# A change to a kernel

A Trainium2 kernel in raw Bass. Each change is traced through the code before it is run; then its result is given, and at the end why.

## The inputs

From the reference program:

~~~python
kernel_name = 'mk_gnn_preln_d1_gnn_r8_f48694'
_drawn_inputs = setup_inputs
def setup_inputs(seed: int=0):
    np.random.seed(seed)
    _w = jnp.asarray
    def _rec_inputs():
        import jax
        import jax.numpy as jnp
        _gk = jax.random.key(seed)
        x = -0.0003713 + 1 * jax.random.normal(jax.random.fold_in(_gk, 1), (12500, 128), jnp.float32)
        src = jax.random.randint(jax.random.fold_in(_gk, 2), (200000,), 0, 12500, jnp.int32)
        dst = jax.random.randint(jax.random.fold_in(_gk, 3), (200000,), 0, 12500, jnp.int32)
        _o = jnp.argsort(dst, stable=True)
        src = src[_o]
        dst = dst[_o]
        edge_attr_48 = -4.21973e-05 + 0.999841 * jax.random.normal(jax.random.fold_in(_gk, 11), (200000, 48), jnp.float32)
        return (x, src, dst, edge_attr_48)
    x, src, dst, edge_attr_48 = _rec_inputs()
    def _L0_gnn_setup():
        import jax, jax.numpy as jnp
        import numpy as np
        N_NODES = 12500
        N_EDGES = 200000
        NODE_DIM = 128
        EDGE_DIM = 48
        HID = 256
        OUT_DIM = 128
        IN_DIM = NODE_DIM + EDGE_DIM
        key = jax.random.key(seed)
        ks = jax.random.split(key, 10)
        def glorot(k, fan_in, fan_out):
            s = (6.0 / (fan_in + fan_out)) ** 0.5
            return jax.random.uniform(k, (fan_in, fan_out), jnp.float32, -s, s)
        return {'x': jax.random.normal(ks[0], (N_NODES, NODE_DIM), jnp.float32), 'edge_attr': jax.random.normal(ks[1], (N_EDGES, EDGE_DIM), jnp.float32), 'edge_index': jax.random.randint(ks[2], (2, N_EDGES), 0, N_NODES, jnp.int64), 'W1': glorot(ks[3], IN_DIM, HID), 'b1': jnp.zeros((HID,), jnp.float32), 'W2': glorot(ks[4], HID, HID), 'b2': jnp.zeros((HID,), jnp.float32), 'W3': glorot(ks[5], HID, OUT_DIM), 'b3': jnp.zeros((OUT_DIM,), jnp.float32)}
    _L0_gnn_all = _L0_gnn_setup()
    _L0_gnn_in = {k: v for k, v in _L0_gnn_all.items() if k in ('W1', 'b1', 'W2', 'b2', 'W3', 'b3')}
    del _L0_gnn_all
    return {'x': x, 'src': src, 'dst': dst, 'edge_attr_48': edge_attr_48, 'L0_gnn_W1': _L0_gnn_in['W1'], 'L0_gnn_b1': _L0_gnn_in['b1'], 'L0_gnn_W2': _L0_gnn_in['W2'], 'L0_gnn_b2': _L0_gnn_in['b2'], 'L0_gnn_W3': _L0_gnn_in['W3'], 'L0_gnn_b3': _L0_gnn_in['b3']}
def setup_inputs(seed=0):
    import zlib
    import numpy as np
    out = dict(_drawn_inputs(seed))
    spreads = {'L0_gnn_b1': (0.0, 0.273), 'L0_gnn_b2': (0.0, 0.1), 'L0_gnn_b3': (0.0, 0.1)}
    factors = {}
    for name, (base, spread) in spreads.items():
        noise = np.random.default_rng([zlib.crc32(name.encode()), seed]).standard_normal(out[name].shape)
        drawn = base * np.exp(spread * noise) if base else spread * noise
        out[name] = jnp.asarray(drawn.astype(out[name].dtype))
    for name, factor in factors.items():
        out[name] = (out[name] * factor).astype(out[name].dtype)
    return out
~~~

## The kernel

This version passes the check below. Parts that the changes do not touch are left out, as marked.

~~~python
from contextlib import ExitStack
import concourse.bass as bass
from concourse import mybir
ALU = mybir.AluOpType
ACT = mybir.ActivationFunctionType
AX = mybir.AxisListType
F32 = mybir.dt.float32
F32R = mybir.dt.float32r
I32 = mybir.dt.int32
def gnn_kernel(nc, x, dst, edge_attr, W1, b1, W2, b2, W3, b3, out):
    N, D = x.shape
    E, ED = edge_attr.shape
    HID = W1.shape[1]
    P = 128
    M = HID // P
    EPS = 1e-5
    PER = 4
    GROUP = P * PER
    NG = -(-E // GROUP)
    TAIL_P = (E - (NG - 1) * GROUP) // PER
    NPG = GROUP * N // E
    GPT = 14
    HALF = GPT // 2
    TILE = NPG * GPT
    TP = TILE // PER
    NT = -(-N // TILE)
    LAST_P = (N - (NT - 1) * TILE) // PER
    BANK = 512
    OVER = BANK - TILE
    WINDOW = 42
    REACH = (WINDOW - 1) / 2
    EARLY = 3
    SLACK = EARLY * NPG
    ROWS = 4
    FULL_ROWS = NG // P
    LAST_G = NG - FULL_ROWS * P
    FAR = float(1 << 20)
    ROW2 = 64
    MAGIC = 1.5 * 2.0 ** 23
    assert N * GROUP == NPG * E and E % PER == 0 and N % PER == 0
    SLOT = 8
    STAGED = HALF * WINDOW
    SHIFT = EARLY + 1
    NB = NT + 1
    assert EARLY + SHIFT == HALF and NG + SHIFT > NT * GPT and NG + SHIFT <= NT * GPT + HALF
    assert WINDOW <= OVER and FULL_ROWS == ROWS - 1
    LOOP_FIRST, LOOP_END, UNROLL = 4, 20, 4
    XSLOTS = 4
    WARM0, WARM1 = 10, 6
    STEPS = NT + 3
    def groups_of(b, half):
        g0 = b * GPT - SHIFT + half * HALF
        if not isinstance(b, int):
            return g0, 0, HALF, HALF
        at = max(0, -g0)
        n = max(0, min(HALF, NG - g0))
        return g0 + at, at, n, min(n, max(at, NG - 1 - g0))
    def nodes_p(t):
        return LAST_P if isinstance(t, int) and t == NT - 1 else TP
    with ExitStack() as ctx:
        def sb(name, shape, dt=F32):
            return ctx.enter_context(nc.sbuf_tensor(name, shape, dt))
        def ps(name, shape, dt=F32):
            return ctx.enter_context(nc.psum_tensor(name, shape, dt))
        def sem(name):
            return ctx.enter_context(nc.semaphore(name))
# ... lines 67 to 74 left out
        b2c = sb("b2c", [P, M])
        b3r = sb("b3r", [P, D])
        zeros = sb("zeros", [P, 1])
        silu_try = sb("silu_try", [P, 1])
# ... lines 79 to 101 left out
        POOL_ZEROS = 2 * TILE
        ACT_ZEROS = (POOL_ZEROS, 14 * TILE, 25 * TILE, NT * TILE + OVER)
# ... lines 104 to 111 left out
        xn = sb("xn", [P, 2, PER, D])
        resid = sb("resid", [P, 2, PER, D])
        hT_hi = sb("hT_hi", [D, TILE], F32R)
        hT_lo = sb("hT_lo", [D, TILE], F32R)
        agg = sb("agg", [ED, TILE])
        agg_hilo = sb("agg_hilo", [ROW2 + ED, TILE], F32R)
        h = sb("h", [P, 2 * M, TILE])
        h1, h2 = h[:, 0:M], h[:, M:2 * M]
        h1_hi = sb("h1_hi", [P, M, TILE], F32R)
        h1_lo = sb("h1_lo", [P, M, TILE], F32R)
        ones = resid[:, 1, 0, :]
        out_t = sb("out_t", [P, 2, PER, D])
        load_w = out_t[:, :, :, :].rearrange("p k q d -> p (k q d)")
        w2_in = load_w[:, 0:M * HID].rearrange("p (m n) -> p m n", m=M)
        w1x_in = load_w[:, M * HID:(M + 1) * HID]
        w1e_in = load_w[0:ROW2 + ED, (M + 1) * HID:(M + 2) * HID]
        gen_rel = h[:, :, :].rearrange("p m n -> p (m n)")[:, 0:NG * PER].rearrange(
            "p (g j) -> p g j", j=PER)
        tile_cols = xn[:, 1].rearrange("p q d -> p (q d)")[:, 0:TILE]
        tile_i = resid[:, 1].rearrange("p q d -> p (q d)")[:, 0:TILE].bitcast(I32)
        gen_raw = resid[:, 0].rearrange("p q d -> p (q d)")[:, 0:PER * ED].rearrange("p (j d) -> p j d", j=PER)
        gen_cols = sb("gen_cols", [P, PER])
        agg_ps = ps("agg_ps", [P, 2, BANK])
        tp = ps("tp", [P, BANK])
        stage = ps("stage", [P, BANK])
        z = ps("z", [P, M, BANK])
        z3 = ps("z3", [P, PER, D])
        row_banks = (z[:, 0, :], z[:, 1, :], z3[:, :, :].rearrange("p q d -> p (q d)"), tp)
        gen_row_banks = row_banks[0:FULL_ROWS] + (stage,)
        invalid_sum = z[0:1, 1, 500:502]
        place_row = z3[0:1, :, :].rearrange("p q d -> p (q d)")
        node_row = stage[0:1, :]
        def rows_turned(c, banks=row_banks):
            return banks[c][:, 0:PER * (P if c < FULL_ROWS else LAST_G)].rearrange("p (j r) -> p j r", j=PER)
        s_weights = sem("weights_loaded")
        s_const = sem("const_loaded")
        s_first = sem("first_dst_loaded")
        s_dst0 = sem("first_dst_rows_loaded")
        s_dst = sem("dst_loaded")
        s_pool_const = sem("pool_const")
        s_pool_zero = sem("pool_zero")
        s_idx = sem("index_step")
        s_small0 = sem("first_offsets_placed")
# ... lines 155 to 191 left out
        s_begun = sem("z3_written_whole")
        s_seeded = sem("z3_holds_b3")
        s_tp = sem("transposed")
        s_hT = sem("hT_hi_ready")
        s_hT_lo = sem("hT_lo_ready")
        s_z1 = sem("z1_ready")
        s_h1 = sem("h1_ready")
        s_h1_hi = sem("h1_hi_ready")
        s_h1_lo = sem("h1_lo_ready")
        s_z2 = sem("z2_ready")
        s_h2 = sem("h2_ready")
        s_z3 = sem("z3_ready")
        s_out = sem("out_ready")
        s_stored = [sem(f"out_stored{k}") for k in range(2)]
        block = ctx.enter_context(nc.Block())
        def wait(eng, s, count):
            if isinstance(count, int) and count <= 0:
                return
            eng.wait_ge(s, count)
        def pipeline(eng, step):
            for i in range(1, LOOP_FIRST):
                step(i, i % UNROLL)
            with eng.Fori(LOOP_FIRST, LOOP_END, UNROLL) as i:
                for u in range(UNROLL):
                    step(i + u, u)
            for i in range(LOOP_END, STEPS):
                step(i, i % UNROLL)
        def where_invalid(eng, engine_type, body):
            eng.wait_ge(s_off, 1)
            _, (flag,) = nc.values_load_multi_w_load_instructions(
                any_invalid[0:1, 0:1], engines=[engine_type], min_val=0, max_val=NG,
                skip_runtime_bounds_check_because="it counts groups")
            with eng.If(flag):
                body()
        def has(i, lag, count):
            return not isinstance(i, int) or 0 <= i - lag < count
        def slot_turn(i, slot, slots=2):
            return (i - slot) // slots + 1
        def added(b, n=0):
            return b * HALF + n
        @block.sync
        def _(sp):
# ... lines 234 to 236 left out
            last_rows = dst[d0:d0 + (LAST_G - 1) * GROUP].rearrange("(r e) -> r e", e=GROUP)
            def load_edges(i, parity, half):
                g0, at, n, full = groups_of(i, half)
                slot = 2 * parity + half
                wait(sp, s_summed, i - 1)
                sp.dma_start(raw[:, slot, at:full].rearrange("p g j d -> p g (j d)"),
                             edge_attr[bass.ds(g0 * GROUP, (full - at) * GROUP), :].rearrange(
                                 "(g p j) d -> p g (j d)", p=P, j=PER)).then_inc(s_edges[slot], 16)
                if full < n:
                    sp.dma_start(raw[0:TAIL_P, slot, full].rearrange("p j d -> p (j d)"),
                                 edge_attr[E - TAIL_P * PER:E, :].rearrange(
                                     "(p j) d -> p (j d)", j=PER)).then_inc(s_edges[slot], 16)
            def load_x(t, slot):
                wait(sp, s_plain, t - XSLOTS + 1)
                np_ = nodes_p(t)
                of = x[bass.ds(t * TILE, np_ * PER), :].rearrange("(q p) d -> p q d", q=PER)
                for a, b in ([(0, TP)] if np_ == TP else [(0, 96), (96, np_)]):
                    sp.dma_start(x_t[a:b, slot], of[a:b]).then_inc(s_x[slot], 16)
            def store(t, parity):
                sp.wait_ge(s_out, t + 1)
                np_ = nodes_p(t)
                to = out[bass.ds(t * TILE, np_ * PER), :].rearrange("(q p) d -> p q d", q=PER)
                for a, b in ([(0, TP)] if np_ == TP else [(0, 96), (96, np_)]):
                    sp.dma_start(to[a:b], out_t[a:b, parity]).then_inc(s_stored[parity], 16)
            sp.dma_start(first_i[:, 0:FULL_ROWS], rows[:, :, 0], allow_slow_non_contiguous=True).then_inc(s_first, 16)
            sp.dma_start(dst_rows[:, 0, :], rows[:, 0, :]).then_inc(s_dst0, 16)
            sp.dma_start(first_i[0:LAST_G - 1, FULL_ROWS:ROWS], last_rows[:, 0:1],
                         allow_slow_non_contiguous=True).then_inc(s_first, 16)
            sp.dma_start(first_i[LAST_G - 1:LAST_G, FULL_ROWS:ROWS],
                         dst[E - n:E - n + 1].rearrange("(r e) -> r e", r=1)).then_inc(s_first, 16)
            load_edges(0, 0, 0)
            sp.dma_start(dst_rows[:, 1:FULL_ROWS, :], rows[:, 1:FULL_ROWS, :]).then_inc(s_dst, 16)
            sp.dma_start(dst_rows[0:LAST_G - 1, FULL_ROWS, :], last_rows).then_inc(s_dst, 16)
            sp.dma_start(dst_rows[LAST_G - 1:LAST_G, FULL_ROWS, 0:n],
                         dst[E - n:E].rearrange("(r e) -> r e", r=1)).then_inc(s_dst, 16)
            sp.dma_start(dst_rows[LAST_G - 1:LAST_G, FULL_ROWS, n:GROUP],
                         dst[E - (GROUP - n):E].rearrange("(r e) -> r e", r=1)).then_inc(s_dst, 16)
            load_edges(0, 0, 1)
            load_x(0, 0)
# ... lines 276 to 282 left out
            sp.dma_start(b2c[:, :], b2.rearrange("(m p) -> p m", p=P), allow_slow_non_contiguous=True).then_inc(s_const, 16)
            sp.dma_start(b3r[:, :], b3.rearrange("(r n) -> r n", r=1).broadcast_to([P, D])).then_inc(s_const, 16)
            sp.dma_start(w3[:, :, :], W3.rearrange("(m p) n -> p m n", p=P)).then_inc(s_const, 16)
            load_x(1, 1)
            for t in (2, 3):
                for half in range(2):
                    load_edges(t, t % 2, half)
                if t == 2:
                    load_x(2, 2)
            def general_loads():
                def load(gr, rows):
                    sp.dma_start(gen_raw[0:rows].rearrange("p j d -> p (j d)"),
                                 edge_attr[bass.ds(gr * GROUP, rows * PER), :].rearrange(
                                     "(p j) d -> p (j d)", j=PER)).then_inc(s_gen_raw, 16)
                load(0, P)
                with sp.Fori(1, NG - 1) as gr:
                    sp.wait_ge(s_gen_sum, gr * NT)
                    load(gr, P)
                sp.wait_ge(s_gen_sum, (NG - 1) * NT)
                load(NG - 1, TAIL_P)
            where_invalid(sp, mybir.EngineType.SP, general_loads)
            def step(i, turn):
                parity = turn % 2
                if has(i, -2, NT):
                    load_x(i + 2, (turn + 2) % XSLOTS)
                for half in range(2):
                    if has(i, -3, NT) or has(i, -3, NB) and half == 0:
                        load_edges(i + 3, 1 - parity, half)
                if has(i, 3, NT):
                    store(i - 3, 1 - parity)
            pipeline(sp, step)
            sp.wait_ge(s_stored[0], 16 * (NT // 2))
            sp.wait_ge(s_stored[1], 16 * (NT // 2 + 1))
        WEIGHTS, CONSTS = 16 * 4, 16 * 4
        @block.gpsimd
        def _(pool):
            pool.iota(window_i[:, :], pattern=[[1, WINDOW]], base=0, channel_multiplier=0).then_inc(s_pool_const, 1)
            pool.iota(centre_i[:, :], pattern=[[NPG * P, ROWS]], base=0,
                      channel_multiplier=NPG).then_inc(s_pool_const, 1)
            pool.memset(zeros[:, :], 0.0).then_inc(s_pool_const, 1)
            pool.memset(ones, 1.0).then_inc(s_pool_const, 1)
            pool.wait_ge(s_pool_const, 4)
            pool.affine_select(out=ident[:, :], in_=ones, compare_op=ALU.is_equal, fill=0.0, base=0,
                               pattern=[[-1, P]], channel_multiplier=1).then_inc(s_pool_const, 1)
            pool.memset(one[:, :], 1.0).then_inc(s_pool_const, 1)
            pool.memset(minus_half[:, :], -0.5).then_inc(s_pool_const, 1)
            pool.memset(agg_hilo[:, :].bitcast(F32), 0.0).then_inc(s_pool_zero, 1)
            pool.memset(w1e_hi[:, :].bitcast(F32), 0.0).then_inc(s_pool_zero, 1)
            pool.memset(w1e_lo[:, :].bitcast(F32), 0.0).then_inc(s_pool_zero, 1)
            pool.memset(agg_carry[:, 0:POOL_ZEROS], 0.0).then_inc(s_carry0, 1)
            def rstd_of(i, parity):
                np_ = nodes_p(i)
                pool.wait_ge(s_eps, i + 1)
                wait(pool, s_xn, i - 1)
                wait(pool, s_nmr, i - 1)
                pool.tensor_tensor(rstd[0:np_, parity], vareps[0:np_, :], minus_half[0:np_, :],
                                   ALU.pow).then_inc(s_rstd, 1)
            def nodes_of(b):
                _, nodes = nc.values_load_multi_w_load_instructions(
                    staged_row[0:1, bass.ds(b * SLOT, HALF)], engines=[mybir.EngineType.Pool],
                    min_val=0, max_val=NT * TILE + OVER - WINDOW,
                    skip_runtime_bounds_check_because="a valid group's first node is a node, else it is the centre")
                return nodes
            def add_staged(b, parity, nodes):
                pool.wait_ge(s_staged, b + 1)
                wait(pool, s_carried, b)
                for n in range(HALF):
                    wait(pool, s_added, added(b, n))
                    into = agg_carry[:, bass.ds(nodes[n], WINDOW)]
                    pool.tensor_tensor(into, staged[:, parity, n, :], into, ALU.add).then_inc(s_added, 1)
            def step(i, turn):
                parity = turn % 2
                if has(i, 0, NT):
                    nodes = nodes_of(i)
                    add_staged(i, parity, nodes)
                if has(i, -1, NT):
                    rstd_of(i + 1, 1 - parity)
            pool.wait_ge(s_pool_const, 7)
            pool.wait_ge(s_off0, 1)
            nodes = nodes_of(0)
            pool.wait_ge(s_carry0, 1)
            add_staged(0, 0, nodes)
            rstd_of(0, 0)
            pool.iota(tile_i[:, :], pattern=[[1, TILE]], base=0, channel_multiplier=0).then_inc(s_pool_zero, 1)
            rstd_of(1, 1)
            pipeline(pool, step)
        @block.scalar
        def _(act):
            def clear_bank(k):
                act.activation(agg_ps[0:ED, k, :], zeros[0:ED, :].broadcast_to([ED, BANK]),
                               ACT.Copy).then_inc(s_clear, 1)
            act.wait_ge(s_pool_const, 3)
            act.activation(silu_try[:, :], zeros[:, :], ACT.Silu)
            def clear_carry(k):
                a, b = ACT_ZEROS[k:k + 2]
                act.activation(agg_carry[:, a:b], zeros[0:ED, :].broadcast_to([ED, b - a]),
                               ACT.Copy).then_inc(s_carry0_act, 1)
            def rel_of(c):
                n = P if c < FULL_ROWS else LAST_G
                act.wait_ge(s_relT, c + 1)
                act.activation(rel[:, c * P:c * P + n, :], rows_turned(c).rearrange("p j r -> p r j"),
                               ACT.Copy).then_inc(s_rel, 1)
            def stage_sums(t, parity):
                act.wait_ge(s_summed, t + 1)
                if not isinstance(t, int) or t > 1:
                    act.wait_ge(s_added, added(t - 1))
                act.activation(staged[:, parity].rearrange("d k w -> d (k w)"),
                               stage[ROW2:ROW2 + ED, 0:STAGED],
                               ACT.Copy).then_inc(s_staged, 1)
            act.activation(stage[:, :], zeros[:, :].broadcast_to([P, BANK]), ACT.Copy).then_inc(s_stage_clear, 1)
            for k in range(2):
                clear_bank(k)
# ... lines 395 to 401 left out
            act.activation(w2_hi[:, :, :].rearrange("p m n -> p (m n)"), w2_in.rearrange("p m n -> p (m n)"),
                           ACT.Copy).then_inc(s_w_hi, 1)
            act.activation(w1x_hi[:, :], w1x_in, ACT.Copy).then_inc(s_w_hi, 1)
            act.wait_ge(s_pool_zero, 3)
            for a in (0, ROW2):
                act.activation(w1e_hi[a:a + ED, :], w1e_in[a:a + ED, :], ACT.Copy).then_inc(s_w_hi, 1)
            def normalize(i, turn):
                np_ = nodes_p(i)
                parity = turn % 2
                act.wait_ge(s_x[turn], 16 * slot_turn(i, turn, XSLOTS) + (16 if np_ != TP else 0))
                act.wait_ge(s_nmr, i + 1)
                wait(act, s_tp, i - 1)
                wait(act, s_plain, i - 1)
                for q in range(PER):
                    ln = act.activation(xn[0:np_, parity, q, :], x_t[0:np_, turn, q, :], ACT.Identity,
                                        bias=nmr[0:np_, parity, q:q + 1], scale=rstd[0:np_, parity, q:q + 1])
                ln.then_inc(s_xn, 1)
            def relu(t):
                n = PER * nodes_p(t)
                act.wait_ge(s_tp, t + 1)
                wait(act, s_z1, M * t)
                act.activation(hT_hi[:, 0:n], tp[:, 0:n], ACT.Relu).then_inc(s_hT, 1)
            def split_agg(t):
                n = PER * nodes_p(t)
                act.wait_ge(s_agg, t + 1)
                wait(act, s_z1, M * t)
                act.activation(agg_hilo[0:ED, 0:n], agg[:, 0:n], ACT.Copy).then_inc(s_agg_hi, 1)
            def seed_b3(t):
                np_ = nodes_p(t)
                act.wait_ge(s_begun, 1)
                wait(act, s_out, t)
                act.activation(z3[0:np_, :, :], b3r[0:np_, :].unsqueeze(1).broadcast_to([np_, PER, D]),
                               ACT.Copy).then_inc(s_seeded, 1)
            def activate2(t, m):
                n = PER * nodes_p(t)
                act.wait_ge(s_z2, M * t + m + 1)
                wait(act, s_z3, t)
                act.activation(h2[:, m, 0:n], z[:, m, 0:n], ACT.Silu,
                               bias=b2c[:, m:m + 1]).then_inc(s_h2, 1)
            def activate1(t):
                n = PER * nodes_p(t)
                for m in range(M):
                    act.wait_ge(s_z1, M * t + m + 1)
                    wait(act, s_h1_lo, M * (t - 1) + m + 1)
                    act.activation(h1[:, m, 0:n], z[:, m, 0:n], ACT.Silu,
                                   bias=b1c[:, m:m + 1]).then_inc(s_h1, 1)
                    act.wait_ge(s_h1, M * t + m + 1)
                    wait(act, s_z2, M * t)
                    act.activation(h1_hi[:, m, 0:n], h1[:, m, 0:n], ACT.Copy).then_inc(s_h1_hi, 1)
            def step(i, turn):
                parity = turn % 2
                if has(i, 1, NT):
                    split_agg(i - 1)
                if has(i, 0, NT) and not (isinstance(i, int) and i == 1):
                    stage_sums(i, parity)
                if has(i, 1, NT):
                    relu(i - 1)
                if has(i, 2, NT):
                    activate2(i - 2, 0)
                if has(i, 1, NT - 2):
                    act.wait_ge(s_carried, i)
                    clear_bank(1 - parity)
                if has(i, 2, NT):
                    activate2(i - 2, 1)
                if has(i, 1, NT):
                    activate1(i - 1)
                if has(i, 2, NT):
                    seed_b3(i - 2)
                if has(i, 0, NT) and not (isinstance(i, int) and i == NT - 1):
                    normalize(i, turn)
                if isinstance(i, int) and i == NT - 2:
                    normalize(i + 1, (turn + 1) % XSLOTS)
            clear_carry(2)
            normalize(0, 0)
            stage_sums(1, 1)
            pipeline(act, step)
        @block.vector
        def _(dve):
            links = [0]
            def link(*together):
                links[0] += len(together)
                for ins in together:
                    ins.then_inc(s_idx, 1)
                dve.wait_ge(s_idx, links[0])
            link(*[dve.memset(tile[:, :], 0) for tile in (g["base"], farthest)])
            dve.wait_ge(s_pool_const, 2)
            link(dve.tensor_scalar(window[:, :], window_i[:, :], -REACH, None, ALU.add),
                 dve.tensor_copy(g["centre"][:, :], centre_i[:, :]))
            link(dve.tensor_scalar(g["tilet"][:, :], g["centre"][:, :], 0.5 - TILE / 2, 1.0 / TILE,
                                   ALU.add, ALU.mult))
            link(dve.tensor_scalar(g["tile"][:, :], g["tilet"][:, :], MAGIC, -MAGIC, ALU.add, ALU.add))
            link(dve.tensor_scalar(g["tile_half"][:, :], g["tile"][:, :], 0.5, -0.25, ALU.mult, ALU.add),
                 dve.tensor_scalar(g["begin"][:, :], g["tile"][:, :], float(TILE), None, ALU.mult))
            link(dve.tensor_scalar(g["pair"][:, :], g["tile_half"][:, :], MAGIC, -MAGIC, ALU.add, ALU.add),
                 dve.tensor_tensor(g["in_tile"][:, :], g["centre"][:, :], g["begin"][:, :], ALU.subtract))
            link(dve.scalar_tensor_tensor(g["parity"][:, :], g["pair"][:, :], -2.0, g["tile"][:, :],
                                          ALU.mult, ALU.add))
            link(dve.tensor_scalar(g["if_before"][:, :], g["parity"][:, :], -2.0 * BANK, float(BANK + TILE),
                                   ALU.mult, ALU.add),
                 dve.tensor_scalar(g["if_behind"][:, :], g["parity"][:, :], -2.0 * BANK, float(BANK - TILE),
                                   ALU.mult, ALU.add),
                 dve.scalar_tensor_tensor(g["at_centre"][:, :], g["parity"][:, :], float(BANK), g["in_tile"][:, :],
                                          ALU.mult, ALU.add))
            row_sets = ((P, slice(0, FULL_ROWS)), (LAST_G, slice(FULL_ROWS, ROWS)))
            dve.wait_ge(s_first, 48)
# ... lines 507 to 510 left out
            def rows_of(c):
                r = P if c < FULL_ROWS else LAST_G
                dve.tensor_scalar(rel_rows[0:r, c, :], dst_rows[0:r, c, :], g["middle"][0:r, c:c + 1], None,
                                  ALU.subtract).then_inc(s_relrow, 1)
            def reduce_of(r, c):
                return dve.tensor_reduce(farthest[0:r, c], rel_rows[0:r, c, :], AX.X, ALU.max,
                                         apply_absolute_value=True)
            dve.wait_ge(s_dst0, 16)
            link(dve.tensor_scalar(rel_rows[:, 0, :], dst_rows[:, 0, :], g["middle"][:, 0:1], None, ALU.subtract),
                 dve.scalar_tensor_tensor(g["before"][:, :], g["place"][:, :], 0.0, g["if_before"][:, :],
                                          ALU.is_lt, ALU.mult),
# ... lines 522 to 533 left out
            dve.scalar_tensor_tensor(g["node"][:, 0:1], g["drift"][:, 0:1], g["valid"][:, 0:1],
                                     g["centre"][:, 0:1], ALU.mult, ALU.add).then_inc(s_small0, 1)
            dve.scalar_tensor_tensor(g["placed"][:, 0:1], g["moved3"][:, 0:1], g["valid"][:, 0:1],
                                     g["at_centre"][:, 0:1], ALU.mult, ALU.add).then_inc(s_small0, 1)
            link(dve.tensor_scalar(g["far"][:, 0:1], g["valid"][:, 0:1], -FAR, FAR, ALU.mult, ALU.add))
            dve.tensor_scalar(rel_rows[:, 0, :], rel_rows[:, 0, :], g["far"][:, 0:1], None,
                              ALU.add).then_inc(s_relrow, 1)
            def load_stats(i, turn):
                np_ = nodes_p(i)
                dve.wait_ge(s_x[turn], 16 * slot_turn(i, turn, XSLOTS) + (16 if np_ != TP else 0))
                wait(dve, s_eps, i)
                wait(dve, s_nmr, i - 1)
                for q in range(PER):
                    st = dve.bn_stats(stats[0:np_, q, :], x_t[0:np_, turn, q, :])
                st.then_inc(s_stats, 1)
            def aggregate_stats(i, parity):
                np_ = nodes_p(i)
                for q in range(PER):
                    mv = dve.bn_aggr(meanvar[0:np_, parity, q, :], stats[0:np_, q, :])
                mv.then_inc(s_mv, 1)
                dve.wait_ge(s_mv, i + 1)
                wait(dve, s_rstd, i)
                dve.tensor_scalar(vareps[0:np_, :], meanvar[0:np_, parity, :, 1], EPS, None,
                                  ALU.add).then_inc(s_eps, 1)
            def shift_of_norm(i, parity):
                np_ = nodes_p(i)
                dve.wait_ge(s_rstd, i + 1)
                wait(dve, s_xn, i - 1)
                dve.scalar_tensor_tensor(nmr[0:np_, parity], meanvar[0:np_, parity, :, 0], -1.0,
                                         rstd[0:np_, parity], ALU.mult, ALU.mult).then_inc(s_nmr, 1)
            def onehot_of(i, parity, half):
                g0, at, n, _ = groups_of(i, half)
                slot, cols_n = 2 * parity + half, (n - at) * PER
                cols = rel[:, :, :].rearrange("p g j -> p (g j)")[:, bass.ds(g0 * PER, cols_n)]
                return dve.tensor_tensor(onehot[:, slot, at * PER:n * PER, :],
                                         window[:, :].unsqueeze(1).broadcast_to([P, cols_n, WINDOW]),
                                         cols.unsqueeze(2).broadcast_to([P, cols_n, WINDOW]), ALU.is_equal)
            def make_onehot(i, parity, half):
                wait(dve, s_summed, i - 1)
                onehot_of(i, parity, half).then_inc(s_onehot, 1)
            def weights_lo():
                dve.wait_ge(s_w_hi, 4)
                dve.wait_ge(s_pool_zero, 4)
                for lo, whole, hi in (
                        (w2_lo[:, :, :].rearrange("p m n -> p (m n)"), w2_in.rearrange("p m n -> p (m n)"),
                         w2_hi[:, :, :].rearrange("p m n -> p (m n)")),
                        (w1x_lo[:, :], w1x_in, w1x_hi[:, :]),
                        (w1e_lo[0:ED, :], w1e_in[0:ED, :], w1e_hi[0:ED, :])):
                    dve.tensor_tensor(lo, whole, hi.bitcast(F32), ALU.subtract).then_inc(s_w_lo, 1)
            dve.wait_ge(s_small0T, 1)
            def offsets_into(row, of, b, first, last, many=1):
                g0 = b * GPT - SHIFT + first
                at, n = first % HALF - (SHIFT if b == 0 and first < HALF else 0), last - first
                into = row[:, b * SLOT:(b + many) * SLOT].rearrange("p (b k) -> p b k", k=SLOT)[:, :, at:at + n]
                return dve.tensor_copy(into, of[:, g0:g0 + many * GPT].rearrange(
                    "p (b k) -> p b k", k=GPT)[:, :, 0:n])
# ... lines 590 to 609 left out
            dve.tensor_tensor(g["node"][:, 1:ROWS], g["kept"][:, 1:ROWS], g["centre"][:, 1:ROWS],
                              ALU.add).then_inc(s_small, 1)
            dve.tensor_tensor(g["placed"][:, 1:ROWS], g["chosen"][:, 1:ROWS], g["at_centre"][:, 1:ROWS],
                              ALU.add).then_inc(s_small, 1)
            make_onehot(1, 1, 0)
            load_stats(0, 0)
# ... lines 616 to 631 left out
            def general_path():
                chain = [0]
                def step_of(ins):
                    chain[0] += 1
                    ins.then_inc(s_gen_chain, 1)
                    dve.wait_ge(s_gen_chain, chain[0])
                def turn(rounds, into, shift, sign):
                    for c in range(ROWS):
                        r = P if c < FULL_ROWS else LAST_G
                        dve.tensor_scalar(rel_rows[0:r, c, :], dst_rows[0:r, c, :], shift[0:r, c:c + 1], None,
                                          sign).then_inc(s_gen_rows, 1)
                    dve.wait_ge(s_gen_relT, ROWS * (rounds + 1))
                    for c in range(ROWS):
                        r = P if c < FULL_ROWS else LAST_G
                        ins = dve.tensor_copy(into[:, c * P:c * P + r, :],
                                              rows_turned(c, gen_row_banks).rearrange("p j r -> p r j"))
                    step_of(ins)
# ... lines 649 to 662 left out
                def group(gr):
                    dve.tensor_copy(gen_cols[:, :], gen_rel[:, bass.ds(gr, 1), :].rearrange(
                        "p g j -> p (g j)")).then_inc(s_gen_chain, 1)
                    with dve.Fori(0, NT) as n:
# ... lines 667 to 673 left out
                        dve.tensor_tensor(into, z3[0:ED, :, :].rearrange("p q d -> p (q d)")[:, 0:TILE], into,
                                          ALU.add).then_inc(s_gen_chain, 1)
                        dve.wait_ge(s_gen_onehot, gr * NT + n + 1)
                        dve.tensor_scalar(gen_cols[:, :], gen_cols[:, :], -float(TILE), None,
                                          ALU.add).then_inc(s_gen_chain, 1)
                    dve.wait_ge(s_gen_chain, gr * (2 * NT + 1) + 2 * NT + 1 + before)
                with dve.Fori(0, NG) as gr:
                    group(gr)
            where_invalid(dve, mybir.EngineType.DVE, general_path)
            def carry_over(t, parity):
# ... lines 684 to 690 left out
                dve.tensor_tensor(agg[:, 0:n], agg_ps[0:ED, parity, 0:n],
                                  agg_carry[:, bass.ds(t * TILE, n)], ALU.add).then_inc(s_agg, 1)
                if has(t, 0, NT - 1):
                    over = agg_carry[:, bass.ds((t + 1) * TILE, OVER)]
                    dve.tensor_tensor(over, agg_ps[0:ED, parity, TILE:BANK], over,
                                      ALU.add).then_inc(s_carried, 1)
            def agg_lo(t):
                n = PER * nodes_p(t)
                dve.wait_ge(s_agg_hi, t + 1)
                dve.tensor_tensor(agg_hilo[ROW2:ROW2 + ED, 0:n], agg[:, 0:n], agg_hilo[0:ED, 0:n].bitcast(F32),
                                  ALU.subtract).then_inc(s_agg_lo, 1)
            def relu_lo(t):
                n = PER * nodes_p(t)
                dve.wait_ge(s_hT, t + 1)
                wait(dve, s_z1, M * t)
                dve.scalar_tensor_tensor(hT_lo[:, 0:n], tp[:, 0:n], 0.0, hT_hi[:, 0:n].bitcast(F32),
                                         ALU.max, ALU.subtract).then_inc(s_hT_lo, 1)
            def h1_lo_part(t, m):
                n = PER * nodes_p(t)
                dve.wait_ge(s_h1_hi, M * t + m + 1)
                wait(dve, s_z2, M * t)
                dve.tensor_tensor(h1_lo[:, m, 0:n], h1[:, m, 0:n], h1_hi[:, m, 0:n].bitcast(F32),
                                  ALU.subtract).then_inc(s_h1_lo, 1)
            def add_x(t, turn):
                np_ = nodes_p(t)
                parity = turn % 2
                dve.wait_ge(s_xn, t + 1)
                wait(dve, s_out, t - 1)
                dve.scalar_tensor_tensor(resid[0:np_, parity].rearrange("p q d -> p (q d)"),
                                         xn[0:np_, parity].rearrange("p q d -> p (q d)"), 0.0,
                                         x_t[0:np_, turn].rearrange("p q d -> p (q d)"),
                                         ALU.max, ALU.add).then_inc(s_plain, 1)
            def finish(t, parity):
                np_ = nodes_p(t)
                dve.wait_ge(s_z3, t + 1)
                dve.wait_ge(s_plain, t + 1)
                wait(dve, s_stored[parity], 16 * (slot_turn(t, parity) - 1))
                dve.tensor_tensor(out_t[0:np_, parity], z3[0:np_, :, :], resid[0:np_, parity],
                                  ALU.add).then_inc(s_out, 1)
            def step(i, turn):
                parity = turn % 2
                first = isinstance(i, int) and i == 1
                if has(i, 1, NT):
                    carry_over(i - 1, 1 - parity)
                if has(i, -2, NB) and not first:
                    make_onehot(i + 2, parity, 0)
                if has(i, 1, NT):
                    agg_lo(i - 1)
                    relu_lo(i - 1)
                if has(i, 3, NT):
                    finish(i - 3, 1 - parity)
                if first:
                    make_onehot(2, 0, 1)
                if has(i, 0, NT) and not (isinstance(i, int) and i == NT - 1):
                    shift_of_norm(i, parity)
                if has(i, 1, NT):
                    add_x(i - 1, (turn - 1) % XSLOTS)
                if first:
                    make_onehot(3, 1, 0)
                if has(i, -1, NT):
                    load_stats(i + 1, (turn + 1) % XSLOTS)
                    dve.wait_ge(s_stats, i + 2)
                if has(i, -2, NT):
                    make_onehot(i + 2, parity, 1)
                if has(i, 1, NT):
                    h1_lo_part(i - 1, 0)
                if has(i, -1, NT):
                    aggregate_stats(i + 1, 1 - parity)
                if has(i, 1, NT):
                    h1_lo_part(i - 1, 1)
                if isinstance(i, int) and i == NT - 2:
                    shift_of_norm(i + 1, 1 - parity)
            pipeline(dve, step)
        @block.tensor
        def _(pe):
            pe.wait_ge(s_pool_const, 6)
            n_groups = [P] * FULL_ROWS + [LAST_G]
            def turn_rows(c):
                r = n_groups[c]
                pe.wait_ge(s_relrow, c + 1)
                for j in range(PER):
                    tr = pe.transpose(rows_turned(c)[:, j, :],
                                      rel_rows[0:r, c, :].rearrange("r (p j) -> r j p", j=PER)[:, j, :],
                                      ident[0:r, 0:r])
                tr.then_inc(s_relT, 1)
# ... lines 776 to 784 left out
            def general_path():
# ... lines 786 to 794 left out
                def group(gr, rows):
                    with pe.Fori(0, NT) as n:
                        pe.wait_ge(s_gen_raw, (gr + 1) * 16)
                        pe.wait_ge(s_gen_onehot, gr * NT + n + 1)
                        for j in range(PER):
                            mm = pe.matmul(z3[0:ED, :, :].rearrange("p q d -> p (q d)")[:, 0:TILE],
                                           gen_raw[0:rows, j, :], gen_onehot[0:rows, j, :],
                                           start=(j == 0), stop=(j == PER - 1))
                        mm.then_inc(s_gen_sum, 1)
                with pe.Fori(0, NG - 1) as gr:
                    group(gr, P)
                group(NG - 1, TAIL_P)
            def batch_of(b):
                if not isinstance(b, int):
                    return 0, GPT
                return (SHIFT if b == 0 else 0), min(GPT, NG + SHIFT - b * GPT)
            def offsets_of(b):
                first, last = batch_of(b)
                _, offsets = nc.values_load_multi_w_load_instructions(
                    direct_row[0:1, bass.ds(b * SLOT, min(last, HALF) - first)], engines=[mybir.EngineType.PE],
                    min_val=0, max_val=2 * BANK - WINDOW,
                    skip_runtime_bounds_check_because="valid groups lie within SLACK of their tile")
                return offsets
            banks = agg_ps[:, :, :].rearrange("p k n -> p (k n)")
            pe.wait_ge(s_clear, 2)
            def sum_tile(b, parity, offsets):
                first, last = batch_of(b)
                wait(pe, s_staged, b)
                wait(pe, s_clear, min(b + 1, NT) if isinstance(b, int) else b + 1)
                for half in range(2):
                    if half * HALF < last:
                        _, _, n, full = groups_of(b, half)
                        slot = 2 * parity + half
                        pe.wait_ge(s_edges[slot], 16 * slot_turn(b, parity) + (16 if full < n else 0))
                        pe.wait_ge(s_onehot, 2 * b + half + 1)
                for at in range(HALF):
                    for j in range(PER):
                        for half in range(2):
                            if not first <= at + half * HALF < last:
                                continue
                            rows = P if at < groups_of(b, half)[3] else TAIL_P
                            edges = raw[0:rows, 2 * parity + half, at, j, :]
                            into = onehot[0:rows, 2 * parity + half, at * PER + j, :]
                            if half == 0:
                                mm = pe.matmul(banks[0:ED, bass.ds(offsets[at - first], WINDOW)], edges, into,
                                               start=False, stop=True, skip_group_check=True, tile_position=(0, 0))
                            else:
                                mm = pe.matmul(stage[ROW2:ROW2 + ED, at * WINDOW:(at + 1) * WINDOW], edges, into,
                                               start=(at == 0 and j == 0), stop=True, skip_group_check=True,
                                               tile_position=(0, ROW2))
                mm.then_inc(s_summed, 1)
            def transposes(t, parity):
                np_ = nodes_p(t)
                pe.wait_ge(s_xn, t + 1)
                wait(pe, s_hT_lo, t)
                for q in range(PER):
                    tr = pe.transpose(tp[:, q * np_:(q + 1) * np_], xn[0:np_, parity, q, :],
                                      ident[0:np_, 0:np_])
                tr.then_inc(s_tp, 1)
            def layer1(t):
# ... lines 855 to 861 left out
                for m in range(M):
                    cols = slice(m * P, (m + 1) * P)
                    wait(pe, s_h2, M * (t - 1) + m + 1)
                    pe.matmul(z[:, m, 0:n], w1x_hi[:, cols], hT_hi[:, 0:n], start=True, stop=False)
                    pe.matmul(z[:, m, 0:n], w1x_lo[:, cols], hT_hi[:, 0:n], start=False, stop=False)
# ... lines 867 to 872 left out
            def layer2(t, b):
# ... lines 874 to 876 left out
                for m in range(M):
                    if m > 0 and b is not None:
                        offsets = offsets_of(b)
                    cols = slice(m * P, (m + 1) * P)
                    for k in range(M):
                        pe.wait_ge(s_h1_hi, M * t + k + 1)
                        pe.matmul(z[:, m, 0:n], w2_hi[:, k, cols], h1_hi[:, k, 0:n], start=(k == 0), stop=False)
                        pe.matmul(z[:, m, 0:n], w2_lo[:, k, cols], h1_hi[:, k, 0:n], start=False, stop=False)
                    for k in range(M):
                        pe.wait_ge(s_h1_lo, M * t + k + 1)
                        mm = pe.matmul(z[:, m, 0:n], w2_hi[:, k, cols], h1_lo[:, k, 0:n],
                                       start=False, stop=(k == M - 1))
                    mm.then_inc(s_z2, 1)
                return offsets
            def layer3(t):
                np_ = nodes_p(t)
                pe.wait_ge(s_seeded, t + 1)
                pe.wait_ge(s_h2, M * t + M)
                for q in range(PER):
                    for k in range(M):
                        mm = pe.matmul(z3[0:np_, q, :], h2[:, k, q * np_:(q + 1) * np_],
                                       w3[:, k, :], start=False, stop=(k == M - 1), skip_group_check=True)
                mm.then_inc(s_z3, 1)
            def step(i, turn):
                parity = turn % 2
                if has(i, 2, NT):
                    offsets = layer2(i - 2, i + 1 if has(i, -1, NB) else None)
                elif has(i, -1, NB):
                    offsets = offsets_of(i + 1)
                if has(i, 1, NT):
                    layer1(i - 1)
                if isinstance(i, int) and i == 1:
                    pe.matmul(z3[:, :, :], ident[:, :], ident[:, :].unsqueeze(1).broadcast_to([P, PER, P]),
                              start=True, stop=True).then_inc(s_begun, 1)
                if has(i, -1, NB):
                    sum_tile(i + 1, 1 - parity, offsets)
                if has(i, 2, NT):
                    layer3(i - 2)
                if has(i, 0, NT):
                    transposes(i, parity)
# ... lines 917 to 921 left out
                turn_rows(c)
            offsets = offsets_of(1)
            pe.wait_ge(s_small, 2)
            pe.wait_ge(s_rel, ROWS)
            for c in range(1, ROWS):
                pe.matmul(node_row[:, c * P:(c + 1) * P], g["node"][:, c:c + 1], ident[:, :], start=True, stop=True)
                pe.matmul(place_row[:, c * P:(c + 1) * P], g["placed"][:, c:c + 1], ident[:, :], start=True, stop=True)
            for c in range(FULL_ROWS):
                pe.matmul(invalid_sum[:, 0:1], g["invalid"][:, c:c + 1], one[:, :],
                          start=(c == 0), stop=(c == FULL_ROWS - 1))
            pe.matmul(invalid_sum[:, 1:2], g["invalid"][0:LAST_G, FULL_ROWS:ROWS], one[0:LAST_G, :],
                      start=True, stop=True, skip_group_check=True).then_inc(s_smallT, 1)
            sum_tile(1, 1, offsets)
            where_invalid(pe, mybir.EngineType.PE, general_path)
            transposes(0, 0)
            pipeline(pe, step)
_INS = ["x", "dst", "edge_attr_48", "L0_gnn_W1", "L0_gnn_b1", "L0_gnn_W2", "L0_gnn_b2", "L0_gnn_W3", "L0_gnn_b3"]
def kernel(**inputs):
    import numpy as _np
    import concourse.bacc as _bacc
    from concourse import mybir as _mybir
    from concourse.bass_utils import run_bass_kernel_spmd as _run
    nc = _bacc.Bacc("TRN2", target_bir_lowering=False, num_devices=1)
    arrays, args = {}, []
    for name in _INS:
        a = _np.ascontiguousarray(inputs[name])
        arrays[f"in_{name}_dram"] = a
        args.append(nc.dram_tensor(f"in_{name}_dram", a.shape, _mybir.dt.from_np(a.dtype), kind="ExternalInput").ap())
    out = nc.dram_tensor("out_0_dram", inputs["x"].shape, _mybir.dt.float32, kind="ExternalOutput").ap()
    gnn_kernel(nc, *args, out)
    r = _run(nc, [arrays], core_ids=[0])
    return r.results[0]["out_0_dram"]
~~~

## The check

Each version is built for the chip and then run in the instruction-level simulator with its race detector on. The run must end, and the outputs must be finite and agree with the reference within bounds. A version can fail by a data race, a semaphore race, a deadlock, NaN or inf, wrong values, a read of memory that it has not written, or a refusal by the build. The simulator fills memory that was never written with NaN and refuses most reads of bytes that still belong to an earlier tile. The race detector takes semaphore waits and drains, with what follows from them, as order. Queue order serves between TensorE's matmuls and transposes, except in the row-tile case below; on another engine it does not order a compute instruction's write after an earlier compute instruction's read, whatever the distance. It also counts as data races, when nothing orders them, two engines on one PSUM bank and 32-partition quadrant, reads included; two matmuls from different row tiles of one tiling mode into one bank and quadrant; and two Pool instructions in which different Q7 cores both read or both write the same 16 partitions, the cores being counted from each operand's start partition. A wait on an engine's compute instruction covers its earlier compute instructions. Most reads of SBUF or PSUM bytes last written under another tensor's name are refused, padding included.

## Change 1, to the kernel above

~~~diff
--- before.py
+++ after.py
@@ -44,7 +44,7 @@
     NB = NT + 1
     assert EARLY + SHIFT == HALF and NG + SHIFT > NT * GPT and NG + SHIFT <= NT * GPT + HALF
     assert WINDOW <= OVER and FULL_ROWS == ROWS - 1
-    LOOP_FIRST, LOOP_END, UNROLL = 4, 20, 4
+    LOOP, PE_LOOP = (4, 20, 4), (2, 26, 2)
     XSLOTS = 4
     WARM0, WARM1 = 10, 6
     STEPS = NT + 3
@@ -136,6 +136,7 @@
         stage = ps("stage", [P, BANK])
         z = ps("z", [P, M, BANK])
         z3 = ps("z3", [P, PER, D])
+        z3_end = z[:, 0, 0:PER // 2 * D].rearrange("p (q d) -> p q d", d=D)
         row_banks = (z[:, 0, :], z[:, 1, :], z3[:, :, :].rearrange("p q d -> p (q d)"), tp)
         gen_row_banks = row_banks[0:FULL_ROWS] + (stage,)
         invalid_sum = z[0:1, 1, 500:502]
@@ -208,14 +209,15 @@
             if isinstance(count, int) and count <= 0:
                 return
             eng.wait_ge(s, count)
-        def pipeline(eng, step):
-            for i in range(1, LOOP_FIRST):
-                step(i, i % UNROLL)
-            with eng.Fori(LOOP_FIRST, LOOP_END, UNROLL) as i:
-                for u in range(UNROLL):
-                    step(i + u, u)
-            for i in range(LOOP_END, STEPS):
-                step(i, i % UNROLL)
+        def pipeline(eng, step, loop=LOOP):
+            first, end, unroll = loop
+            for i in range(1, first):
+                step(i, i % unroll)
+            with eng.Fori(first, end, unroll) as i:
+                for u in range(unroll):
+                    step(i + u, (first + u) % unroll)
+            for i in range(end, STEPS):
+                step(i, i % unroll)
         def where_invalid(eng, engine_type, body):
             eng.wait_ge(s_off, 1)
             _, (flag,) = nc.values_load_multi_w_load_instructions(
@@ -256,8 +258,14 @@
                 sp.wait_ge(s_out, t + 1)
                 np_ = nodes_p(t)
                 to = out[bass.ds(t * TILE, np_ * PER), :].rearrange("(q p) d -> p q d", q=PER)
-                for a, b in ([(0, TP)] if np_ == TP else [(0, 96), (96, np_)]):
-                    sp.dma_start(to[a:b], out_t[a:b, parity]).then_inc(s_stored[parity], 16)
+                if np_ == TP:
+                    sp.dma_start(to, out_t[0:TP, parity]).then_inc(s_stored[parity], 16)
+                    return
+                for half in range(2):
+                    quarters = slice(half * PER // 2, (half + 1) * PER // 2)
+                    sp.wait_ge(s_out, t + 1 + half)
+                    for a, b in ((0, 96), (96, np_)):
+                        sp.dma_start(to[a:b, quarters], out_t[a:b, parity, quarters]).then_inc(s_stored[parity], 16)
             sp.dma_start(first_i[:, 0:FULL_ROWS], rows[:, :, 0], allow_slow_non_contiguous=True).then_inc(s_first, 16)
             sp.dma_start(dst_rows[:, 0, :], rows[:, 0, :]).then_inc(s_dst0, 16)
             sp.dma_start(first_i[0:LAST_G - 1, FULL_ROWS:ROWS], last_rows[:, 0:1],
@@ -312,7 +320,7 @@
                     store(i - 3, 1 - parity)
             pipeline(sp, step)
             sp.wait_ge(s_stored[0], 16 * (NT // 2))
-            sp.wait_ge(s_stored[1], 16 * (NT // 2 + 1))
+            sp.wait_ge(s_stored[1], 16 * (NT // 2 + 3))
         WEIGHTS, CONSTS = 16 * 4, 16 * 4
         @block.gpsimd
         def _(pool):
@@ -434,6 +442,9 @@
                                ACT.Copy).then_inc(s_seeded, 1)
             def activate2(t, m):
                 n = PER * nodes_p(t)
+                if m == 1 and isinstance(t, int) and t == NT - 1:
+                    act.activation(z3_end[0:LAST_P], b3r[0:LAST_P, :].unsqueeze(1).broadcast_to(
+                        [LAST_P, PER // 2, D]), ACT.Copy).then_inc(s_seeded, 1)
                 act.wait_ge(s_z2, M * t + m + 1)
                 wait(act, s_z3, t)
                 act.activation(h2[:, m, 0:n], z[:, m, 0:n], ACT.Silu,
@@ -456,8 +467,13 @@
                     stage_sums(i, parity)
                 if has(i, 1, NT):
                     relu(i - 1)
+                last = isinstance(i, int) and i >= NT - 1
+                if last and i == NT + 1:
+                    seed_b3(i - 2)
                 if has(i, 2, NT):
                     activate2(i - 2, 0)
+                if last and i <= NT:
+                    seed_b3(i - 2)
                 if has(i, 1, NT - 2):
                     act.wait_ge(s_carried, i)
                     clear_bank(1 - parity)
@@ -465,7 +481,7 @@
                     activate2(i - 2, 1)
                 if has(i, 1, NT):
                     activate1(i - 1)
-                if has(i, 2, NT):
+                if has(i, 2, NT) and not last:
                     seed_b3(i - 2)
                 if has(i, 0, NT) and not (isinstance(i, int) and i == NT - 1):
                     normalize(i, turn)
@@ -725,6 +741,14 @@
                 dve.wait_ge(s_z3, t + 1)
                 dve.wait_ge(s_plain, t + 1)
                 wait(dve, s_stored[parity], 16 * (slot_turn(t, parity) - 1))
+                if isinstance(t, int) and t == NT - 1:
+                    half = PER // 2
+                    dve.tensor_tensor(out_t[0:np_, parity, 0:half], z3[0:np_, 0:half, :], resid[0:np_, parity, 0:half],
+                                      ALU.add).then_inc(s_out, 1)
+                    dve.wait_ge(s_z3, t + 2)
+                    dve.tensor_tensor(out_t[0:np_, parity, half:PER], z3_end[0:np_], resid[0:np_, parity, half:PER],
+                                      ALU.add).then_inc(s_out, 1)
+                    return
                 dve.tensor_tensor(out_t[0:np_, parity], z3[0:np_, :, :], resid[0:np_, parity],
                                   ALU.add).then_inc(s_out, 1)
             def step(i, turn):
@@ -890,12 +914,16 @@
                 return offsets
             def layer3(t):
                 np_ = nodes_p(t)
-                pe.wait_ge(s_seeded, t + 1)
+                last = isinstance(t, int) and t == NT - 1
+                pe.wait_ge(s_seeded, t + (2 if last else 1))
                 pe.wait_ge(s_h2, M * t + M)
                 for q in range(PER):
+                    into = z3_end[:, q - PER // 2, :] if last and q >= PER // 2 else z3[:, q, :]
                     for k in range(M):
-                        mm = pe.matmul(z3[0:np_, q, :], h2[:, k, q * np_:(q + 1) * np_],
+                        mm = pe.matmul(into[0:np_], h2[:, k, q * np_:(q + 1) * np_],
                                        w3[:, k, :], start=False, stop=(k == M - 1), skip_group_check=True)
+                    if last and q == PER // 2 - 1:
+                        mm.then_inc(s_z3, 1)
                 mm.then_inc(s_z3, 1)
             def step(i, turn):
                 parity = turn % 2
@@ -934,7 +962,7 @@
             sum_tile(1, 1, offsets)
             where_invalid(pe, mybir.EngineType.PE, general_path)
             transposes(0, 0)
-            pipeline(pe, step)
+            pipeline(pe, step, PE_LOOP)
 _INS = ["x", "dst", "edge_attr_48", "L0_gnn_W1", "L0_gnn_b1", "L0_gnn_W2", "L0_gnn_b2", "L0_gnn_W3", "L0_gnn_b3"]
 def kernel(**inputs):
     import numpy as _np
~~~

### Trace

1. Hunks in order.
 - Loop constants: LOOP (4,20,4), PE_LOOP (2,26,2).
 - `z3_end`: alias of `z[:, 0, 0:256]`, viewed as two quarters of 128 columns.
 - `pipeline`: takes a loop, with turn `(first + u) % unroll`.
 - `store`: the last tile goes out in two halves, waiting on `s_out` and incrementing `s_stored[1]`; the closing wait becomes 16*(NT//2+3).
 - `activate2`: for the last t and m == 1, ACT writes b3 into `z3_end` and increments `s_seeded`.
 - ACT `step`: `seed_b3` moves earlier for i >= NT-1.
 - `finish`: the last tile is done in two halves, with two `s_out` increments and `s_z3` up to t+2.
 - `layer3`: the last tile waits for `s_seeded` t+2, sends q = 2, 3 to `z3_end`, and increments `s_z3` twice.
 - PE uses PE_LOOP.

2. Sizes. NG = 391, NPG = 32, TILE = 448, TP = 112, NT = 28, LAST_P = 101, NB = 29, STEPS = 31. The last tile has t = 27 and n = 404 columns.

3. Loop change. For the other engines `(4 + u) % 4 = u`, as before. On PE, step 1 is static, 2..25 are looped and 26..30 are static. Turn is (2+u)%2, so step 2 has parity 0 and step 3 parity 1. Does the symbolic form suit i = 2? Step 2 does layer2(0), layer1(1), sum_tile(3), layer3(0) and transposes(2). sum_tile(3, 1) waits for `s_edges` at 16*((3-1)//2+1) = 32, which the loads of batches 1 and 3 supply. `s_clear` wants 4: two initial clears plus those of ACT steps 2 and 3 follow the one at step 1 closely enough, the count being one initial pair plus one per step from i = 1 (3 at i = 1, 4 at i = 2). At i = 25, sum_tile(26) is full: 395 - 364 = 31 >= 14, and b+1 = 27 <= NT. The `s_begun` matmul stays in static step 1. Printed waits stay nonnegative: layer1(1) wants `s_h2` >= 1 and 2. Lines of layer1 and layer2 are left out, so their other waits cannot be judged. The printed part closes.

4. Moved seeds. ACT step 27 runs activate2(25,0), seed_b3(25), activate2(25,1). Step 28 does the same for tile 26. Step 29 runs seed_b3(27), activate2(27,0), activate2(27,1). Each seed runs exactly once, and step 30 has none since 30-2 = 28 is outside NT. Can the earlier seed form a cycle? seed_b3(26) waits for `s_out` >= 26, that is finish(25) in DVE step 28. Ahead of it there are agg_lo(27) and relu_lo(27), fed by split_agg(27) and relu(27), both earlier in ACT step 28. finish(25) also needs `s_z3` >= 26 from layer3(25) in PE step 27, seeded in ACT step 27. That is no cycle on the printed lines (carry_over is partly left out). seed_b3(27) waits for `s_out` >= 27, that is finish(26), which needs layer3(26) in PE step 28. It needs `s_seeded` 27 and `s_h2` 54, both produced in ACT step 28. No deadlock.

5. Counts in the tail. `s_seeded` reaches 28 with seed_b3(27) and 29 with the `z3_end` copy; layer3(27) waits for 29. Its q = 1, k = 1 matmul raises `s_z3` to 28, and the last one to 29. `finish` waits for 28, then for t+2 = 29. `s_out` goes to 28 and 29, which the two `store` halves wait for as t+1 and t+2. `s_stored[1]`: 13 full odd tiles plus 4 DMAs make 17 = 28//2+3. The `s_stored[0]` count is untouched at 14. All agree.

6. Banks while the halves overlap. DVE reads `z3[0:101, 0:2]` while PE may be writing `z3_end` in z's bank 0. z3 is its own bank, so no two engines share a bank here. Accumulation bits: layer2(27) wrote z columns 0:404 in all four quadrants with a start, so bits over 0:256 are set and `start=False` adds to the seeded b3. The Trainium skill's page PSUM — Partial Sum Buffer says ScalarE writes leave the bits alone and a matmul adds where the bit is set. The values would be right. h2 columns q*101:(q+1)*101 end at 404, in range.

7. The new ACT write, with its neighbours. In step 29 ACT issues
 `act.activation(h2[:, m, 0:n], z[:, m, 0:n], ACT.Silu` with m = 0, reading z[0:128, 0, 0:404] and raising `s_h2` to 55. Between the two activate2 calls only `if has(i, 1, NT - 2)` stands, and 28 < 26 is false, so there is no wait. activate2(27, 1) then begins with
 `act.activation(z3_end[0:LAST_P], b3r[0:LAST_P, :]...)`, writing z[0:101, 0, 0:256]. The `act.wait_ge(s_z2, M * t + m + 1)` comes after this write, and waits for PE anyway.

8. Does PE order it? PE's writes to z[:, 0] end at `s_z2` = 55, which ACT waited for before activate2(27,0). That closes write against write between PE and ACT, and PE is then in z's bank 1 for m = 1. It says nothing of ACT's own read of bank 0.

9. Is there any wait on `s_h2` >= 55 in ACT before the copy? The printed ACT code never waits on `s_h2`. Could another engine's chain stand in? The last waits before the copy are `s_z2` >= 55 and `s_z3` >= 27, both met before the read starts. So ACT's write over 101 partitions x 256 columns follows its own read with nothing but queue order, which the check does not take on ACT for a write after a read. Elsewhere such reuse carries a wait: `activate1` waits for `s_h1_lo`, whose producer waited for `s_h1_hi`, before rewriting h1; `load_stats` waits for `s_eps` before rewriting stats. Here the pair stays open on every schedule, since step 29 is static and always reached.

10. Weighing. Loop bounds, seed order, semaphore totals, bank separation and accumulation bits hold on the printed lines. The one open place is the seeding of `z3_end` right behind the Silu that reads the same bytes of z's bank 0. The forecast is a data race between those two ACT instructions at tile 27, with results otherwise correct.

Verdict before the run: it fails with a data race (chance of passing: 10 in 100).

### Result

The version failed with a data race.

~~~text
RaceCondition: Single-core race (core 0)
WRITE(z) without proper synchronization with prior op READ(z) which is Activation instruction #432, but this WRITE is only synchronized with Activation instructions through #430.
Prior Instruction I-2193 : ACT Activation wait:S[z3_ready]>=27 out=[dt.float32@h_set+896:[[1792, 128], [1, 404]]] in=[dt.float32@z_set:[[1024, 128], [1, 404]], dt.float32@b2c_set:[[2, 128], [1, 1]], 1, 0] func=ActivationFunctionType.Silu  update:S[h2_ready]++1
Current Instruction I-2194 : ACT Activation out=[dt.float32@z_set:[[1024, 101], [1, 256]]] in=[dt.float32@b3r_set:[[128, 101], [0, 2], [1, 128]], 0, 1, 0] func=ActivationFunctionType.Copy  update:S[z3_holds_b3]++1
~~~

## Trying a fix

Step 9 found it. READ(z) #432 is I-2193, `activate2(27, 0)`, raising `h2_ready` to 55; WRITE(z) is I-2194, the `z3_end` copy, synchronized only through #430. The copy needs `s_h2` >= M * 27 + 1 = 55 first. No other printed place has this slip.

~~~diff
--- before.py
+++ after.py
@@ -444,4 +444,5 @@
                 n = PER * nodes_p(t)
                 if m == 1 and isinstance(t, int) and t == NT - 1:
+                    act.wait_ge(s_h2, M * t + m)
                     act.activation(z3_end[0:LAST_P], b3r[0:LAST_P, :].unsqueeze(1).broadcast_to(
                         [LAST_P, PER // 2, D]), ACT.Copy).then_inc(s_seeded, 1)
~~~

The wait for 55 completes the bank 0 Silu before the copy. That Silu is already queued, so no cycle arises, and the increment to 56 comes after the wait. No total changes. The remaining risk is the tail that the race hid: the split `layer3`, `finish` and `store`. Their counts of 29 for `s_seeded`, `s_z3` and `s_out` and 17 DMAs agree, and their banks are ordered, so passing is likely. Chance of passing: 92 in 100.

The patched version passed the check.

The run confirms that the wait for 55 cures the fault and that the split tail passes this check; the patched version was not run on a chip. The wait orders only the Copy and what follows it on ACT behind the Silu. The same wait could stand in ACT's `step`, before `activate2(i - 2, 1)`. The change was run as a whole, so no hunk is proven alone.

## Why change 1 failed

The deciding rule is the check's: outside TensorE, queue order does not order a compute instruction's write after an earlier compute instruction's read. Before the change PE alone wrote this bank at these steps, and the printed `layer1` waits for `s_h2` before it does so; ACT only read it.

Harm on a chip is unclear. The Trainium skill's page ScalarE: Activation LUTs says back-to-back ACTIVATEs overlap by about 93 ns, so the Copy may start before the Silu has ended. Both walk the columns upward from 0, so damage looks unlikely, but neither run shows what a chip would do.

The trace in hindsight. Steps 7 to 9 decided it. Step 3 is false in "two initial clears plus those of ACT steps 2 and 3": the count of 4 is the two initial clears plus those of steps 1 and 2, as its own closing parenthesis implies. Step 7 is false in "only `if has(i, 1, NT - 2)` stands": `if last and i <= NT:` with its `seed_b3(i - 2)` stands there too, but 29 <= 28 is false, so it adds no wait. Neither slip touches the finding.

Steps 3 and 4 leave parts of layer1, layer2 and carry_over open because lines are left out. The patched version keeps the new PE loop, moved seeds, semaphore totals and accumulation onto seeded b3, so the check accepts them together. That settles those doubts for the check, not for a chip. No second fault showed.

To carry over. When a change makes an engine other than TensorE write bytes that the same engine read earlier, look for that last read and for something that orders the write after it: a wait on the read's completion count, a wait on something that follows from that completion, or a drain. A wait for the matmul that produced the data is met before the read and does not cover it.
